# A change to a kernel

A Trainium2 kernel in Tile. Each change is traced through the code before it is run; then its result is given, and at the end why.

## The inputs

From the reference program:

~~~python
kernel_name = 'mk_conv_preact_d4_conv_nchw1024_54e504'
~~~

The reference program's inputs, by name, type and shape:

~~~text
x: float32 [1, 1024, 64, 64]
L0_conv_log_A: float32 [64]
L0_conv_dt_w: float32 [1, 64]
L0_conv_dt_b: float32 [1]
L0_conv_ln_w: float32 [64, 64]
L0_conv_ln_b: float32 [64, 64]
L1_conv_weight: float32 [1024, 1024]
L1_conv_bias: float32 [1024, 1]
L2_conv_in_proj_w: float32 [3072, 1024]
L2_conv_in_proj_b: float32 [3072]
L2_conv_dw_w: float32 [1024, 1, 3]
L2_conv_dw_b: float32 [1024]
L2_conv_dbc_w: float32 [34, 1024]
L2_conv_dbc_b: float32 [34]
L2_conv_A_log: float32 [2, 8]
L2_conv_Dparam: float32 [2]
L2_conv_mobius: float32 [2, 4]
L2_conv_out_proj_w: float32 [1024, 1024]
L2_conv_out_proj_b: float32 [1024]
L3_conv_weight: float32 [1024, 1024]
L3_conv_bias: float32 [1024, 1]
~~~

## The kernel

This version passes the check below. Parts that the changes do not touch are left out, as marked.

~~~python
from contextlib import ExitStack
import numpy as np
import concourse.bass as bass
import concourse.tile as tile
from concourse import mybir
from concourse.ap import dram_disjoint_views
from concourse._compat import with_exitstack
F32 = mybir.dt.float32
BF16 = mybir.dt.bfloat16
I32 = mybir.dt.int32
F32R = mybir.dt.float32r
AF = mybir.ActivationFunctionType
ALU = mybir.AluOpType
AX = mybir.AxisListType
PSUM = bass.MemoryType.PSUM
DRAM = bass.MemoryType.DRAM
P = 128
# ... lines 18 to 22 left out
FB = N // NB
# ... lines 24 to 40 left out
W1, WX, WR, WG, WO, W3 = range(6)
NW = 3
KH = CT // 2
OG = 2
NG = KH // OG
NP = NB // 2
# ... lines 47 to 63 left out
_CST = [("ident", P), ("fold", LC), ("same", P), ("upto", LC), ("far", LC), ("eye", LC), ("eye8", S),
        ("from", 1), ("to", NK), ("group", P), ("row", P),
        ("gx", NT), ("gy", NT), ("flip", 7)]
def _columns(spec):
    at, out = 0, {}
# ... lines 69 to 75 left out
def tile_net(ctx: ExitStack, tc: tile.TileContext, x, par_d, cst_d, w_d, w2_d, dbcw_d, out):
    nc = tc.nc
    const = ctx.enter_context(tc.tile_pool(name="const", bufs=1))
    psum = ctx.enter_context(tc.tile_pool(name="psum", bufs=2, space=PSUM))
# ... lines 80 to 82 left out
    dram = ctx.enter_context(tc.tile_pool(name="dram", bufs=1, space=DRAM))
# ... lines 84 to 89 left out
    s2_d = {m: dram.tile([7, 7, P, 2 * QO], F32, name=f"s2_{m}_d") for m in (WG, WO, W3)}
# ... lines 91 to 100 left out
        at = PAR[name].start + i
# ... lines 102 to 104 left out
    def load(nb, d):
        at = places.pop(0)
        places.append(at)
# ... lines 108 to 111 left out
    small = ctx.enter_context(tc.tile_pool(name="small", bufs=2))
    images = ExitStack()
    xpool = images.enter_context(tc.tile_pool(name="xres", bufs=1))
# ... lines 115 to 122 left out
    def finish_of(steps):
        while True:
            try:
                next(steps)
# ... lines 127 to 138 left out
    def moments(name, tiles, some=None, mv=None):
        if mv is None:
            mv = small.tile([P, 2, CT], F32, tag="gn_mv", name=f"{name}_mv")
        for i in range(len(tiles)) if some is None else some:
            nc.vector.bn_aggr(mv[:, :, i], stats[:, tiles[i]].rearrange("p a b -> p (a b)"))
        n = len(tiles)
        return mv if some is not None else (mv[:, 0, :n], mv[:, 1, :n])
# ... lines 146 to 148 left out
    def norm_steps(name, mean, var, n=CT, layernorm=False, finer=False):
# ... lines 150 to 171 left out
        scale = yield from rsqrt(v, n, f"{name}_r")
# ... lines 173 to 176 left out
    nc.vector.tensor_copy(src, cst[:, CST["from"]].to_broadcast([P, NK]))
# ... lines 178 to 180 left out
    with tc.tile_pool(name="spec", bufs=1) as sp:
        rows = sp.tile([NSPEC, DH + NF2], F32, name="spec")
        nc.gpsimd.memset(rows, 0.0)
        for at in (BF, CF):
# ... lines 185 to 188 left out
    sort_pool = tc.tile_pool(name="sort", bufs=1, side="right")
    sorts = sort_pool.__enter__()
# ... lines 191 to 195 left out
    def make_scores():
# ... lines 197 to 205 left out
        rs = yield from rsqrt(dd, HEADS, "mb")
# ... lines 207 to 266 left out
    def sort_work():
# ... lines 268 to 301 left out
            yield "take"
            nc.scalar.copy(new.rearrange("p c w -> p (c w)"), pt[:w, : 2 * rows])
        now, other = lines
        negate(now.rearrange("p c (u s l) -> p (c u) s l", s=2, l=2)[:, :, 1])
        for k in range(1, 13):
            if k > bits:
                t, t2 = turned_
                yield from turn_over(now, t)
                for bit in reversed(range(k - bits)):
                    yield "compare"
                    compare(t, t2, bit)
                    t, t2 = t2, t
                yield from turn_over(t, now)
            for bit in reversed(range(min(k, bits))):
                yield "compare"
                compare(now, other, bit)
                now, other = other, now
            if k + 1 < bits:
                v = now.rearrange("p c (u t s l) -> p (c u) t s l", t=2, s=2, l=2 ** k)
                negate(v[:, :, 0, 1])
                negate(v[:, :, 1, 0])
            elif k + 1 == bits:
                v = now.rearrange("p c (s l) -> p c s l", s=2)
                for s in range(2):
                    eng.tensor_scalar(v[:, :, s], v[:, :, s], flip[:, s : s + 1], None, ALU.mult)
            elif k < 12:
                i = k - bits + 2
                eng.tensor_scalar(now, now, flip[:, i : i + 1], None, ALU.mult)
        eng.tensor_copy(order_i, now[:, 1])
        yield "take"
        nc.gpsimd.dma_start(perm_d.rearrange("(a p) o -> a (p o)", p=P), order_i)
        yield "take"
        for h in range(HEADS):
            r0, full = h * LC + S, (NK - 1) * LT
            perm = perm_d[h * N : (h + 1) * N]
            for idx in (src, dst_):
                nc.gpsimd.dma_start(idx[r0 : r0 + LT, : NK - 1],
                                  perm[:full].rearrange("(k r) o -> r (k o)", r=LT))
                nc.gpsimd.dma_start(idx[r0 : r0 + N - full, NK - 1 :], perm[full:])
    coming = [None]
    def sort_on(quiet, n):
        while coming[0] is not None:
            was = coming[0]
            if was == "compare":
                if n == 0 or not quiet:
                    return
                n -= 1
            coming[0] = next(order, None)
            if was != "compare" or coming[0] != "compare":
                return
    def pause(n, first=None):
        yield first
        for _ in range(n - 1):
            yield
    def sum_weights(m, pool, dma, parts=2, lag=(0, 0)):
        half = KH * OG * P // parts
        for g, at in ((g, slice(i * half, (i + 1) * half)) for g in range(NG) for i in range(parts)):
            def t(name, src=None):
                w = pool.tile([P, half], F32, tag=f"s_{name}", name=f"s{m}_{g}_{name}_{at.start}", bufs=1)
                if src is not None:
                    dma.dma_start(w, src)
                return w
            a = [t(f"a{i}", w_d[m, g, i][:, at]) for i in range(4)]
            yield from pause(1 + lag[0])
            s3 = t("s3")
            nc.gpsimd.tensor_tensor(s3, a[0], a[2], ALU.subtract)
            nc.gpsimd.tensor_tensor(a[2], a[2], a[3], ALU.add)
            nc.gpsimd.tensor_tensor(a[0], a[2], a[0], ALU.subtract)
            nc.gpsimd.tensor_tensor(a[1], a[1], a[0], ALU.subtract)
            yield from pause(1 + lag[1], True)
# ... lines 372 to 407 stand in the diff
            tc.tile_pool(name="wsum0", bufs=1, side="right") as wsum0, \
            tc.tile_pool(name="l0", bufs=2) as l0, tc.tile_pool(name="ps0", bufs=2, space=PSUM) as ps0, \
            tc.manual_schedule(engines={E_.DVE, E_.Activation, E_.Pool, E_.PE, E_.SP}):
        NU, NI = CT // CH * 2, CT // CH * 2 * NPIECE
        low = {}
        def half(u):
            c, h = divmod(u, 2)
            return image[:, c * CH : (c + 1) * CH, :] if h else low[c]
        def bring(u):
            c, h = divmod(u, 2)
            if h == 0:
                low[c] = (lx if c in (1, 2) else lx2).tile([P, CH, HN], F32, tag="low", name=f"low{c}")
            nc.sync.dma_start(half(u), x[c * CH * P : (c + 1) * CH * P, h * HN : (h + 1) * HN].rearrange(
                "(ct p) n -> p ct n", p=P))
        def keep(c):
            return nc.sync.dma_start(x0_d[c * CH * P : (c + 1) * CH * P, :HN].rearrange(
                "(ct p) n -> p ct n", p=P), low[c])
        for u in (0, 1, 2, 3, 4, 5, 7):
            bring(u)
        negA0 = const.tile([P, 2], F32, name="negA0")
        nc.scalar.activation(negA0, par[:, PAR["logA"]], AF.Exp)
        nc.vector.tensor_scalar_mul(negA0, negA0, -1.0)
        negA = const.tile([P, S], F32, name="negA")
        nc.scalar.activation(negA, par[:, PAR["Alog"]], AF.Exp)
        nc.vector.tensor_scalar_mul(negA, negA, -1.0)
        dtm = l0.tile([P, T0, P], F32, name="dtm", bufs=1)
        for t in range(T0):
            nc.gpsimd.tensor_scalar(dtm[:, t, :], cst[:, CST["row"]], pcol("dtw", t), None, ALU.mult)
        carry = l0.tile([P, 2, T0], F32, name="carry", bufs=1)
        sum0 = l0.tile([P, CT, 2 * NPIECE], F32, name="sum0", bufs=1)
        sq0 = l0.tile([P, CT, 2 * NPIECE], F32, name="sq0", bufs=1)
        nc.vector.memset(sum0, 0.0)
        nc.vector.memset(sq0, 0.0)
        nmean0 = l0.tile([P, CT], F32, name="nmean0", bufs=1)
        def unit_stats(u, some):
            c, h = divmod(u, 2)
            for j in some:
                k, i = divmod(j, 4)
                nc.vector.bn_stats(stats[:, c * CH + k, 4 * h + i, :], half(u)[:, k, i * FB : (i + 1) * FB])
        norms = {}
        def norm_chunk(c):
            at = slice(c * CH, (c + 1) * CH)
            mean, var = moments(f"gn0_{c}", range(c * CH, c * CH + CH))
            nc.vector.tensor_copy(mean0[:, at], mean)
            nc.vector.tensor_scalar_mul(nmean0[:, at], mean, -1.0)
            norms[c] = yield from norm_steps(f"gn0_{c}", mean, var, CH, layernorm=True)
        xn, XT, PD, A, dt, PB = {}, {}, {}, {}, {}, {}
        def normalize(n):
            u, j = divmod(n, 4)
            q, k = divmod(j, CH)
            scale, bias = norms[u // 2]
            xn[n] = l0.tile([P, 2, TR, HW // 4], F32, tag=f"xn{k}", name=f"xn{n}")
            part = half(u)[:, k, :].rearrange("p (r a g w) -> p a g r w", r=TR, a=2, g=2)[:, q]
            nc.scalar.activation(xn[n], part, AF.Identity, bias=bias[:, k : k + 1], scale=scale[:, k : k + 1])
        def tile_in(u, t, k):
            v = xn[4 * u + CH * (t // 8) + k].rearrange("p g r w -> p (g r w)")
            return v.rearrange("p (g b j) -> p g j b", g=2, j=4)[:, t // 4 % 2, t % 4]
        def turn_in(i, share, tag="tp"):
            u, g = divmod(i, NPIECE)
            XT[i] = l0.tile([P, 4, CH * P], F32, tag="xt", name=f"xt{i}", bufs=10)
            for b in range(2):
                pt = (psum if tag == "tp" else ps0).tile([P, FB], F32, tag=tag, name=f"xpt{i}_{b}")
                for j in range(2):
                    t = 4 * g + 2 * b + j
                    for k in range(CH):
                        nc.tensor.transpose(pt[:, (CH * j + k) * P : (CH * j + k + 1) * P],
                                            tile_in(u, t, k), ident)
                for j in range(2):
                    at = (u % 2) * T0 + 4 * g + 2 * b + j
                    to, ps = XT[i][:, 2 * b + j, :], pt[:, j * CH * P : (j + 1) * CH * P]
# ... lines 478 to 517 left out
        def turn_back(i):
            PB[i] = []
            for k in range(CH):
                pb = ps0.tile([P, FB], F32, tag="pb", name=f"pb{i}_{k}")
                for j in range(4):
                    nc.tensor.transpose(pb[:, j * P : (j + 1) * P], XT[i][:, j, k * P : (k + 1) * P], ident)
                PB[i].append(pb)
# ... lines 525 to 533 left out
        def squares(u, j, g=None):
# ... lines 535 to 538 left out
            if g is None:
# ... lines 540 to 545 left out
        sums = (None for m in (W1, WX) for _ in sum_weights(m, wsum0, nc.gpsimd, lag=(1, 0)))
        LEAD = 7
        scores = make_scores()
        def score(n):
            for _ in range(n):
                next(scores, None)
# ... lines 552 to 554 left out
        chain = norm_chunk(0)
        for _ in range(3):
            next(chain)
            score(4)
        finish_of(chain)
# ... lines 560 to 563 left out
        turn_in(1, range(4), "pb")
        for _ in scores:
            pass
# ... lines 567 to 569 left out
        turn_in(3, (1, 3), "pb")
# ... lines 571 to 577 left out
        chain = norm_chunk(1)
        decay(0, 1)
        decay(0, 2)
        next(chain)
        normalize(5)
        turn_in(4, ())
        next(chain)
        row_dt(4)
        next(chain)
# ... lines 587 to 593 left out
        for i in range(NI):
# ... lines 595 to 599 left out
            if i == 0:
                finish_of(chain)
                chain = iter(())
# ... lines 603 to 617 left out
            for v, some in todo.get(i, ()):
                unit_stats(v, some)
            if i in (3, 11):
                chain = norm_chunk(2 if i == 3 else 3)
            next(chain, None)
# ... lines 623 to 631 left out
            next(sums, None)
        for _ in sums:
            pass
# ... lines 635 to 649 left out
    wpool = one_step.enter_context(tc.tile_pool(name="wts", bufs=5, reuse_waits="tile"))
    gemm.append(one_step.enter_context(tc.tile_pool(name="gemm", bufs=2, space=PSUM)))
    bpool = one_step.enter_context(tc.tile_pool(name="bsets", bufs=KH, reuse_waits="tile"))
# ... lines 653 to 655 left out
    def b_sets(B, make, quick=False, eng=None):
        def plain(name, row, col, upto=KH):
            B.setdefault(name, [])
            for k in range(len(B[name]), upto):
                t = b_tile(name, k, B["name"])
                make(t, row * KH + k, col)
                B[name].append(t)
# ... lines 663 to 690 left out
    def multiply(m, B, put, add, fine=False, begun=False):
        for g in range(NG):
# ... lines 693 to 697 left out
            def some(to, w, name, fresh, o, ks=range(KH)):
# ... lines 699 to 701 left out
            def product(to, i, name, fresh):
                w = weights(m, g, i)
                for o in range(OG):
                    some(to, w, name, fresh, o)
# ... lines 706 to 711 left out
            if begun and g == 0:
                a = banks(one, 1)
                wb, wa = weights(m, g, 1), weights(m, g, 0)
                for to, w, name, o, then in ((b, wb, "b21", 0, None), (b, wb, "b21", 1, True),
                                             (a, wa, "b11", 0, True), (a, wa, "b11", 1, "rest")):
                    some(to, w, name, True, o, range(2))
                    if then:
                        yield then
                for to, w, name, fn in ((b, wb, "b21", put), (a, wa, "b11", add)):
                    for o in range(OG):
                        some(to, w, name, True, o, range(2, KH))
                    out(fn, 0, 0, to)
                    yield
            else:
                yield from product(b, 1, "b21", True)
# ... lines 727 to 729 left out
                yield from product(a, 0, "b11", True)
# ... lines 731 to 733 left out
            yield from product(b, 6, "b22", True)
            out(put, 0, 1, b)
            yield
            yield from product(a, 4, "t2", False)
# ... lines 738 to 740 left out
            yield from product(b, 5, "t3", True)
            out(put, 1, 1, b)
            yield
            yield from product(a, 3, "t1", False)
# ... lines 745 to 747 left out
            yield from product(b, 2, "t4", False)
            out(add, 1, 0, b)
            yield
    last_B = [None]
    def run(pairs, mats, make, put, add, before=None, after=None, last_eng=None, fine=False, tell=False, B=None, begun=None, quick=False):
        def sets(i):
            B = begun if begun and i == 0 else {"name": f"{mats[0]}_{pairs[i]}"}
            def steps():
                if before is not None:
                    before(pairs[i])
                yield from b_sets(B, lambda t, ct, col: make(t, ct, 2 * pairs[i] + col), quick=quick or i == 0,
                                  eng=last_eng if i == len(pairs) - 1 else None)
            return B, steps()
        if B is None:
            B, steps = sets(0)
            for _ in range(5 if begun is None else 0):
                next(steps)
        else:
            steps = iter(())
        for i, pair in enumerate(pairs):
            late = steps
            nxt, steps = sets(i + 1) if i + 1 < len(pairs) else (None, iter(()))
            left = 7 * NG * len(mats)
            for m in mats:
                for half in multiply(m, B, lambda o, c, ps: put(m, o, 2 * pair + c, ps),
                                     lambda o, c, ps: add(m, o, 2 * pair + c, ps), fine, begun and i == 0):
                    if half:
                        yield True
                        if half == "rest":
                            for _ in range(5):
                                next(late)
                        continue
                    if tell:
                        yield False
                    left -= 1
                    next(steps if left < 5 else late, None)
                    yield
            if after is not None:
                after(pair)
            last_B[0], B = B, nxt
    def normed(norm):
        def make(t, ct, nb):
            scale, bias = norm[ct]
            nc.scalar.activation(t, X[nb][:, ct, :], AF.Identity, bias=bias, scale=scale)
        return make
    def pointwise(name, m, bias_name, order, src, dst):
        norm = {}
        columns(range(CT), finish_of(norm_steps(f"gn{name}", mean1, var1)), norm)
        def before(pair):
            for nb in (2 * pair, 2 * pair + 1):
                if X[nb] is None:
                    load(nb, src)
        def put(m, o, nb, ps):
            part = X[nb][:, o, :]
            nc.vector.scalar_tensor_tensor(part, ps, pcol(bias_name, o), part, ALU.add, ALU.add)
        def add(m, o, nb, ps):
            part = X[nb][:, o, :]
            nc.vector.tensor_tensor(part, ps, part, ALU.add)
            take_stats(nb, o)
        def after(pair):
            for nb in (2 * pair, 2 * pair + 1):
                save(nb, dst)
        yield from run(order, [m], normed(norm), put, add, before, after, quick=True)
    sum_pool = tc.tile_pool(name="sums", bufs=1, side="right")
    sum1 = sum_pool.__enter__()
    def forget(pairs):
        for pair in pairs:
            X[2 * pair] = X[2 * pair + 1] = None
    EARLY, LATE = [0, 1], [2, 3]
    forget(EARLY)
    order = sort_work()
    coming[0] = next(order)
# ... lines 820 to 826 stand in the diff
            sort_on(not busy, (0, 0, 0, 0, 3, 2, 1, 2, 1, 3, 3, 3, 0, 0)[i % 14])
            if i == last - 6:
                chain = norm_steps("gn2a", *moments("gn2a", FIRST), len(FIRST), finer=True)
            elif last - 6 < i < last - 1:
                next(chain)
            elif i == last - 1:
                columns(FIRST, finish_of(chain), norm2)
                mv2 = moments("gn2b", SECOND, range(2))
                name = f"{WX}_{EARLY[0]}"
                begun = {"name": name, **{b: [b_tile(b, k, name) for k in range(2)] for b in ("b21", "b11")}}
                for b, row in (("b21", 1), ("b11", 0)):
                    for k in range(2):
                        normed(norm2)(begun[b][k], row * KH + k, 2 * EARLY[0])
        for _ in sums:
            pass
    sum_pool.__exit__(None, None, None)
    def before2(pair):
# ... lines 844 to 851 stand in the diff
        rg_pools.append(at)
        part[o, nb] = at.tile([P, FB], F32, tag="rg", name=f"rg{o}_{nb}")
        nc.scalar.copy(part[o, nb], ps)
    def add2b(m, o, nb, ps):
        r = part.pop((o, nb))
        nc.vector.tensor_tensor(r, ps, r, ALU.add)
        silus.append((o, nb, r))
    def activate(n, dma=nc.sync):
        for o, nb, r in silus[:n]:
            nc.scalar.activation(r, r, AF.Silu, bias=pcol("bin", CT + o))
        for o, nb, r in silus[:n]:
            dma.dma_start(res_d[o * P : (o + 1) * P, nb * FB : (nb + 1) * FB], r)
        del silus[:n]
    with tc.tile_pool(name="l2a", bufs=2) as pa, tc.tile_pool(name="l2a2", bufs=1) as pa2, \
            tc.tile_pool(name="ps2a", bufs=1, space=PSUM) as psa:
        NV = P + HEADS * NF
        both = pa.tile([P, CT, NV], F32, name="both", bufs=1)
        row = pa2.tile([P, TPB, HEADS, NF2], F32, name="row", bufs=1)
        carry = pa.tile([P, CT, 2], F32, name="carry", bufs=1)
        end = pa.tile([P, CT], F32, name="end", bufs=1)
        xs, done, accs = {}, {}, {}
        dbcb = par[:, PAR["dbcb"]]
        def tok_rows(t0, q, n, c0, h):
            return tok_d[h * N + t0 : h * N + t0 + q * P, c0 : c0 + n].rearrange("(q p) c -> p q c", p=P)
        def conv(o, nb):
            side = nb % 2
            xo = xs[o]
            n = f"{o}_{nb}"
            cv = psa.tile([P, FB], F32, tag="cv", name=f"cvp{n}", bufs=2)
            if side == 1:
                nc.vector.tensor_copy(carry[:, o, :], xo[:, 2 * FB :])
            at = side * FB
            nc.scalar.activation(cv, xo[:, at : at + FB], AF.Identity, bias=pcol("dwb", o),
                                 scale=pcol("dww", 3 * o))
            for t in (1, 2):
                nc.vector.scalar_tensor_tensor(cv, xo[:, at + t : at + t + FB], pcol("dww", 3 * o + t), cv,
                                               ALU.mult, ALU.add)
            if nb == NB - 1:
                e = end[:, o : o + 1]
                nc.vector.tensor_scalar(e, xo[:, 2 * FB : 2 * FB + 1], pcol("dww", 3 * o), pcol("dwb", o),
                                        ALU.mult, ALU.add)
                nc.vector.scalar_tensor_tensor(e, xo[:, 2 * FB + 1 :], pcol("dww", 3 * o + 1), e,
                                               ALU.mult, ALU.add)
            return o, nb, cv
        def turn(o, nb, cv):
            pair, side = divmod(nb, 2)
            h, c0 = o // KH, (o % KH) * P
            t0 = nb * FB - 1
            n = f"{o}_{nb}"
            xt = pa.tile([P, TPB, NV], F32, tag="xt", name=f"l2xt{n}", bufs=3)
            for q0 in (0, 2):
                pt = ps_tp(f"l2pt{n}_{q0}")[:, : 2 * NV]
                for q in range(2):
                    nc.tensor.matmul(pt[:, q * NV : (q + 1) * NV], cv[:, (q0 + q) * P : (q0 + q + 1) * P],
                                     both[:, o, :], start=True, stop=True)
                nc.scalar.copy(xt[:, q0 : q0 + 2, :].rearrange("p q c -> p (q c)"), pt)
            if pair not in accs:
                accs[pair] = pa.tile([P, 2 * TPB + 1, HEADS * NF], F32, tag="acc", name=f"acc{pair}", bufs=2)
            acc = accs[pair][:, side * TPB : (side + 1) * TPB, :]
            old = acc if nb in done else dbcb.unsqueeze(1).to_broadcast([P, TPB, HEADS * NF])
            done[nb] = True
            nc.gpsimd.tensor_tensor(acc, xt[:, :, P:], old, ALU.add)
            xt = xt[:, :, :P]
            if nb == 0:
                nc.sync.dma_start(tok_d[h * N : h * N + P - 1, c0 : c0 + P], xt[1:, 0, :])
                nc.sync.dma_start(tok_rows(t0 + P, TPB - 1, P, c0, h), xt[:, 1:, :])
            else:
                nc.sync.dma_start(tok_rows(t0, TPB, P, c0, h), xt)
        def put2a(m, o, nb, ps):
            pair, side = divmod(nb, 2)
            if side == 0:
# ... lines 923 to 927 left out
            nc.scalar.copy(xs[o][:, 2 + side * FB : 2 + (side + 1) * FB], ps)
        CONVS = 2
        have, ready, due, due2, due3, made = set(), [], [], [], [], []
        def add2a(m, o, nb, ps):
            pair, side = divmod(nb, 2)
            part = xs[o][:, 2 + side * FB : 2 + (side + 1) * FB]
# ... lines 934 to 936 left out
            if side == 0:
                ready.append((o, nb))
                if (o, nb + 1) in have:
                    ready.append((o, nb + 1))
            elif (o, nb - 1) in have:
                ready.append((o, nb))
# ... lines 943 to 950 left out
        def follow_on():
            for o, nb, ps in made:
                cv = pa.tile([P, FB], F32, tag="cv", name=f"cv{o}_{nb}", bufs=4)
                nc.scalar.activation(cv, ps, AF.Silu)
                due2.append((o, nb, cv))
            made[:] = []
        def finish(pair):
            n = 2 * TPB
            yield
            acc = accs[pair].rearrange("p b (h f) -> p b h f", h=HEADS)
            if pair == NP - 1:
                nc.vector.memset(acc[:, n], 0.0)
                nc.scalar.activation(end, end, AF.Silu)
                pe = ps_tp("end_pt")
                nc.tensor.transpose(pe[:CT, :P], end, ident)
                et = pa.tile([CT, P], F32, name="end_t", bufs=1)
                nc.scalar.copy(et, pe[:CT, :P])
                for h in range(HEADS):
                    nc.sync.dma_start(tok_d[h * N + N - 1 : h * N + N, :DH].rearrange("a (b c) -> (a b) c", c=P),
                                      et[h * KH : (h + 1) * KH, :])
                pz = ps_tp("end_dbc")
                for o in range(CT):
                    nc.tensor.matmul(pz[:1, : HEADS * NF], end[:, o : o + 1], both[:, o, P:], start=(o == 0), stop=(o == CT - 1))
                nc.vector.tensor_tensor(accs[pair][:1, n], pz[:1, : HEADS * NF], dbcb[:1], ALU.add)
                n += 1
            def t(name):
                w = pa.tile([P, 2 * TPB + 1, HEADS], F32, tag=f"sp_{name}", name=f"sp_{name}{pair}", bufs=1)
                return w[:, :n]
            f = acc[:, :n]
            v, m, e, u, d = t("v"), t("m"), t("e"), t("u"), t("d")
            lots = [(0, TPB, row), (TPB, TPB, row)]
            if pair == NP - 1:
                lots = [(0, TPB, row), (TPB, 3, spare[0]), (TPB + 3, n - TPB - 3, spare[1])]
            def split(b0, q, to, at, c):
                for h in range(HEADS):
                    x = f[:, b0 : b0 + q, h, c : c + S].unsqueeze(2).to_broadcast([P, q, 2, S])
                    parts = to[:, :q, h, at : at + KW].rearrange(
                        "p b (a c) -> p b a c", c=HS)[:, :, :, h * S : (h + 1) * S]
                    hi, lo = parts[:, :, HI[at]], parts[:, :, LO[at]]
                    nc.vector.tensor_scalar(hi.bitcast(I32), x.bitcast(I32), 12, 12, ALU.logical_shift_right,
                                            ALU.logical_shift_left)
                    nc.vector.tensor_tensor(lo, x, hi, ALU.subtract)
            nc.vector.tensor_copy(v, f[:, :, :, 0])
            nc.vector.tensor_scalar(m, v, 0.0, None, ALU.max)
            nc.scalar.activation(e, v, AF.Abs)
            nc.scalar.activation(e, e, AF.Exp, scale=-1.0)
            for i, lot in enumerate(lots):
                if i == 0 or lot[2] is not row:
                    split(*lot, CF, 1 + S)
            nc.vector.tensor_scalar(u, e, 1.0, None, ALU.add)
            nc.vector.tensor_scalar(d, u, -1.0, None, ALU.add)
            nc.vector.tensor_tensor(d, e, d, ALU.subtract)
            nc.vector.reciprocal(v, u)
            nc.vector.tensor_tensor(d, d, v, ALU.mult)
            nc.scalar.activation(u, u, AF.Ln)
            nc.vector.tensor_tensor(u, u, d, ALU.add)
            nc.vector.tensor_tensor(u, u, m, ALU.add)
            nc.vector.tensor_tensor(f[:, :, :, 1 : 1 + S], f[:, :, :, 1 : 1 + S],
                                    u.unsqueeze(3).to_broadcast([P, n, HEADS, S]), ALU.mult)
            for i, (b0, q, to) in enumerate(lots):
                if i and to is row:
                    yield
                    yield
                    split(b0, q, to, CF, 1 + S)
                split(b0, q, to, BF, 1)
                nc.vector.tensor_copy(to[:, :q, :, DT], u[:, b0 : b0 + q])
                t0 = pair * 2 * FB + b0 * P - 1
                full = min(q, 2 * TPB - b0)
                for h in range(HEADS):
                    dma = nc.gpsimd if h and pair == NP - 1 else nc.sync
                    if t0 < 0:
                        dma.dma_start(tok_d[h * N : h * N + P - 1, DH:], to[1:, 0, h, :])
                        dma.dma_start(tok_rows(t0 + P, q - 1, NF2, DH, h), to[:, 1:q, h, :])
                    else:
                        dma.dma_start(tok_rows(t0, full, NF2, DH, h), to[:, :full, h, :])
                    if full < q:
                        dma.dma_start(tok_d[h * N + N - 1 : h * N + N, DH:], to[:1, full, h, :])
        forget(LATE)
        with tc.manual_schedule(engines={E_.DVE, E_.PE, E_.Pool, E_.Activation}):
# ... lines 1030 to 1036 stand in the diff
                    n = len(SECOND)
                    if chain is None:
                        moments("gn2b", SECOND, range(2, 4), mv2)
                        chain = norm_steps("gn2b", mv2[:, 0, :n], mv2[:, 1, :n], n, finer=True)
                        turns = 0
                    turns += 1
                    if turns < 3:
                        next(chain), next(chain)
                    else:
                        columns(SECOND, finish_of(chain), norm2)
                if half:
                    if coming[0] == "take":
# ... lines 1049 to 1054 stand in the diff
                    follow_on()
                if half is not None:
                    continue
                i += 1
# ... lines 1059 to 1068 stand in the diff
            def next_units(upto):
                nonlocal given
                if given < upto:
                    given += 1
                    next(units, None)
            while ready or due or due2 or due3:
                follow()
                next_units(8)
                next_units(8)
                follow_on()
                next_units(8)
                activate(len(silus))
            spare = []
            for i in range(2):
                w = pa.tile([P, 2 + 2 * FB], F32, tag="xs", name=f"row{i}", bufs=4)[:, : 3 * HEADS * NF2]
                nc.gpsimd.memset(w, 0.0)
# ... lines 1085 to 1094 stand in the diff
        for g in (*G2, *B2[0], *B2[1]):
            nc.gpsimd.memset(g.bitcast(F32), 0.0)
        eye8 = cst[:KW, CST["eye8"]]
        turn = cst[:, CST["ident"].start : CST["fold"].stop]
        rows, decay_, steps_ = {}, {}, {}
        y_views = dram_disjoint_views(y_d[:, :], 4)
        def gather(k):
            rows[k] = g = pgat.tile([P, DH + NF2], F32, tag="g", name=f"g{k}")
            nc.gpsimd.indirect_dma_start(
                out=g[:, :], out_offset=None, in_=tok_d[:, :],
                in_offset=bass.IndirectOffsetOnAxis(ap=src[:, k : k + 1], axis=0),
            )
        def step_sums(k):
            steps_[k] = ds = pb.tile([P, LC], F32, tag="ds", name=f"ds{k}")
            nc.scalar.activation(ds, cst[:, CST["upto"]], AF.Identity, scale=rows[k][:, DH + DT : DH + DT + 1])
        def turn_rows(k):
            pr = ps_tp(f"pr{k}")
            R, BC, D = pr[:, :LC], pr[:, LC : LC + P + LC], pr[:, 2 * LC + P : 3 * LC + P]
            nc.tensor.matmul(BC, rows[k][:, DH + CF : DH + CF + 2 * KW], turn, start=True, stop=True)
            nc.tensor.matmul(R, cst[:, CST["same"]], steps_.pop(k), start=True, stop=True)
            return R, BC, D
        def spread_decay(k, R, BC, D):
            bts, cd = B2[k % 2]
            nc.vector.tensor_copy(bts[:KW], BC[KW:, :P])
            cj = pb.tile([P, 1], F32, tag="cj", name=f"cj{k}")
            nc.vector.scalar_tensor_tensor(D, R, 1.0, cst[:, CST["eye"]], ALU.mult, ALU.mult,
                                           accum_out=cj)
            nc.vector.scalar_tensor_tensor(D, R, cj, cst[:, CST["far"]], ALU.subtract, ALU.max)
            E = decay_[k] = pb.tile([P, S, LC], F32, tag="E", name=f"E{k}")
            nc.vector.tensor_tensor(E, D.unsqueeze(1).to_broadcast([P, S, LC]),
                                    negA.unsqueeze(2).to_broadcast([P, S, LC]), ALU.mult)
            nc.vector.tensor_tensor(cd[:KW], BC[:KW, P:].unsqueeze(1).to_broadcast([KW, S, LC]),
                                    eye8.unsqueeze(2).to_broadcast([KW, S, LC]), ALU.mult)
        def cross(k):
            bts, cd = B2[k % 2]
            pg = psb.tile([P, FB], F32, tag="g", name=f"pg{k}")
            nc.tensor.matmul(pg, bts, cd.rearrange("p s t -> p (s t)"), start=True, stop=True)
            return pg
        def weigh(k, pg):
            E = decay_.pop(k)
            Ef = E.rearrange("p s t -> p (s t)")
            nc.vector.tensor_tensor(Ef, Ef, pg, ALU.mult)
            K = pg[:, :LC]
            nc.vector.tensor_reduce(K, E.rearrange("p s t -> p t s"), AX.X, ALU.add)
            for h in range(HEADS):
                at = slice(h * LC, (h + 1) * LC)
                nc.vector.tensor_tensor(G2[k % 2][at, at], K[at], diag[at], ALU.add)
        def apply(k):
            py = psb.tile([P, FB], F32, tag="y", name=f"py{k}")
            nc.tensor.matmul(py, G2[k % 2], rows[k][:, :DH], start=True, stop=True)
            if k + 1 < NK:
                for h in range(HEADS):
                    nc.scalar.copy(rows[k + 1][h * LC : h * LC + S, :DH], py[h * LC : h * LC + S])
            y = rows.pop(k)[:, :DH]
            nc.scalar.copy(y, py)
            return y
        def scatter(k, y):
            nc.gpsimd.indirect_dma_start(
# ... lines 1153 to 1159 stand in the diff
                gather(k)
            while given < first:
                next_units(total)
                if len(silus) > 3:
                    activate(4)
            step_sums(0)
            for k in range(-1, NK + 1):
                upto = first + (k + 2) * (total - first) // (NK + 2)
                if 4 < k + 5 < NK:
                    gather(k + 5)
                turned = turn_rows(k + 1) if k + 1 < NK else None
                if k > 0:
                    weigh(k - 1, pgs.pop(k - 1))
                if turned is not None:
                    spread_decay(k + 1, *turned)
                if k + 2 < NK:
                    step_sums(k + 2)
                next_units(upto)
                y = apply(k - 1) if k > 0 else None
                if 0 <= k < NK:
                    pgs[k] = cross(k)
                if k + 1 < NK:
                    nc.scalar.activation(decay_[k + 1], decay_[k + 1], AF.Exp)
                if y is not None:
                    scatter(k - 1, y)
                next_units(upto)
                if given // 2 % 14 != 12:
                    next(sums, None)
                if len(silus) > 3:
                    activate(4)
            while given < total:
                next_units(total)
            next(units, None)
            while silus:
                activate(4, nc.gpsimd)
            for _ in sums:
                pass
    rg_pool.__exit__(None, None, None)
    one_step.close()
    images.close()
    wq = ctx.enter_context(tc.tile_pool(name="wq", bufs=10, reuse_waits="tile"))
    xq = ctx.enter_context(tc.tile_pool(name="xq", bufs=4, reuse_waits="tile"))
    bq = ctx.enter_context(tc.tile_pool(name="bq", bufs=13, reuse_waits="tile"))
    tq = ctx.enter_context(tc.tile_pool(name="tq", bufs=2, reuse_waits="tile"))
    yq = ctx.enter_context(tc.tile_pool(name="yq", bufs=2, reuse_waits="tile"))
    pq = ctx.enter_context(tc.tile_pool(name="pq", bufs=2, space=PSUM))
    JOB, HALVES = 49, {"C": (0, 0), "Q": (1, 1), "V": (1, 0)}
    def two_steps(jobs, norm2):
        kinds = [kind for kind, _, _ in jobs]
        turning = kinds.index("last")
        orders = [ORDER_B if kind == "out" else ORDER_A for kind in kinds]
        orders[turning - 1 : turning + 1] = ORDER_C, ORDER_D
        norm3 = {}
        at = {}
        held = {}
        inner = {}
        bank = {}
        def then(slot, f):
            at.setdefault(slot, []).append(f)
        def tile_of(j, name):
            if (j, name) not in held:
                held[j, name] = bq.tile([P, KH, FB], F32, tag="b", name=f"q{name}_{jobs[j][1]}_{jobs[j][2]}")
            return held[j, name]
        def piece(t, row, col):
            return t[:, 2 * row : 2 * row + 2, col * QB : (col + 1) * QB]
        def rows_of(d, row, nb, k0=0, n=KH):
            r0 = (row * KH + k0) * P
            return d[r0 : r0 + n * P, nb * FB : (nb + 1) * FB].rearrange("(k p) n -> p k n", p=P)
        def fetch(d, pair, row, col, key):
            held[key] = t = xq.tile([P, KH, FB], F32, tag="x", name="x" + "_".join(map(str, key)))
# ... lines 1230 to 1268 left out
        def next_norm(s0):
            for row, slot, after, last in ((0, 44, (4, 4, 5, 5), 5), (1, 56, (3, 3, 4, 4), 5)):
# ... lines 1271 to 1274 left out
                def go_on(steps=steps):
                    next(steps[0])
# ... lines 1277 to 1282 left out
        def plan(j):
# ... lines 1284 to 1290 left out
            if kind != "out":
                for name, row, col, slot, when in (
                        (("b11", 0, 0, -7, 1), ("b12", 0, 1, -3, 2), ("b21", 1, 0, 6, 12), ("b22", 1, 1, 8, 14))
                        if order is ORDER_D else
                        (("b11", 0, 0, -25, -14), ("b12", 0, 1, -14, -3), ("b21", 1, 0, -10, -1), ("b22", 1, 1, 1, 8))):
                    on(slot, fetch, src_d, pair, row, col, (j, "x", name))
                    for k in range(KH):
                        on(when + (k // 2 if when in (1, 12) and order is ORDER_D else k), fill, j, name, row, col, k)
# ... lines 1299 to 1301 left out
                if order is ORDER_D:
# ... lines 1303 to 1308 left out
            if order is ORDER_C:
# ... lines 1310 to 1317 left out
            if order is not ORDER_D:
                at[s0 + late[3][0]].insert(0, lambda: alias("t4", "b22" if order is ORDER_C else "t2"))
# ... lines 1320 to 1325 left out
            q0 = 7 * max(order.index("P5"), order.index("P7") if order is ORDER_D else 0)
            for row, col, slot in ((0, 0, 3), (1, 1, 9), (1, 0, 11), (0, 1, 13)) if order is ORDER_C else ():
# ... lines 1328 to 1330 left out
            for row, col, slot, both in ((0, 0, 3, False), (1, 1, 8, False), (1, 0, 10, True),
                                         (0, 1, 12, False)) if order is not ORDER_C else ():
# ... lines 1333 to 1353 left out
            if kind == "last":
                c0 = 7 if order is ORDER_D else 0
# ... lines 1356 to 1402 left out
        def emit(j, outer, kind, row, col, ps):
# ... lines 1404 to 1418 left out
            if outer == "P7" and orders[j] is ORDER_C:
# ... lines 1420 to 1449 left out
        for slot in range(min(at), max(max(at), end + 6) + 1):
# ... lines 1451 to 1459 left out
    with tc.manual_schedule(engines={E_.DVE, E_.PE, E_.Pool, E_.Activation}):
        two_steps([job for pair in range(NP) for job in (("gate", WG, pair), ("out", WO, pair))]
                  + [("last", W3, pair) for pair in range(NP)], norm2)
# ... lines 1463 to 1470 left out
def _constants():
# ... lines 1472 to 1482 left out
    c[:, CST["from"]] = HEADS * N + np.where(r < S, h * S + r, HEADS * S)
# ... lines 1484 to 1494 left out
def kernel(**inputs):
    import concourse.bacc as _bacc
    from concourse.bass_utils import run_bass_kernel_spmd as _run
# ... lines 1498 to 1543 left out
~~~

## The check

Each version is built for the chip and then run in the instruction-level simulator with its race detector on. The run must end, and the outputs must be finite and agree with the reference within bounds. A version can fail by a data race, a semaphore race, a deadlock, NaN or inf, wrong values, a read of memory that it has not written, or a refusal by the build. The simulator fills memory that was never written with NaN and refuses most reads of bytes that still belong to an earlier tile. Tile gives a tile its slot at its first write; tiles of one tag take their slots in the order in which the code first writes them, while other ready work may be reordered; a deadlock over slots is found when the kernel is built. The race detector takes semaphore waits and drains, with what follows from them, as order. Queue order serves between TensorE's matmuls and transposes, except in the row-tile case below; on another engine it does not order a compute instruction's write after an earlier compute instruction's read, whatever the distance. It also counts as data races, when nothing orders them, two engines on one PSUM bank and 32-partition quadrant, reads included; two matmuls from different row tiles of one tiling mode into one bank and quadrant; and two Pool instructions in which different Q7 cores both read or both write the same 16 partitions, the cores being counted from each operand's start partition. A wait on an engine's compute instruction covers its earlier compute instructions. Most reads of SBUF or PSUM bytes last written under another tensor's name are refused, padding included.

## Change 1, to the kernel above

~~~diff
--- before.py
+++ after.py
@@ -372,36 +372,40 @@
             for d, w in zip(s_d[m][g], (a[2], a[0], s3, a[1])):
                 dma.dma_start(d[:, at], w)
             yield
-    def sum_weights2(m, pool, dma, width=P, lag=(0, 0)):
+    def sum_weights2(m, pool, dma, width=P, gaps=(3, 2, 0, 2, 1), split=False):
         eng = nc.gpsimd
         def sub(out, a, b):
             eng.tensor_tensor(out, a, b, ALU.subtract)
+        def rest(n, busy=None):
+            if n:
+                yield from pause(n, busy)
         for c in range(2 * QO // width):
             at = slice(c * width, (c + 1) * width)
             w = pool.tile([P, 7, 4, width], F32, tag="s2", name=f"s2_{m}_{c}", bufs=1)
             for i, block in ((0, 0), (1, 1), (2, 3), (5, 2)):
                 dma.dma_start(w[:, i], w2_d[m - NW, 4 * block : 4 * block + 4, :, at].rearrange("j p e -> p j e"))
-            yield from pause(1 + lag[0])
+            yield from rest(gaps[0])
             eng.tensor_tensor(w[:, 3], w[:, 5], w[:, 2], ALU.add)
             sub(w[:, 5], w[:, 0], w[:, 5])
+            if split:
+                yield True
             sub(w[:, 4], w[:, 3], w[:, 0])
             sub(w[:, 6], w[:, 1], w[:, 4])
-            if lag[1] is not None:
-                yield from pause(1 + lag[1], True)
+            yield from rest(gaps[1], True)
             for j, block in enumerate((0, 1, 3)):
                 dma.dma_start(s2_d[m][3:, j, :, at].rearrange("i p e -> p i e"), w[:, 3:, block])
-            if lag[1] is None:
-                yield True
+            yield from rest(gaps[2])
             a11, a12, a21, a22 = (w[:, :, j] for j in range(4))
             eng.tensor_tensor(a22, a21, a22, ALU.add)
             sub(a21, a11, a21)
+            if split:
+                yield True
             sub(a11, a22, a11)
             sub(a12, a12, a11)
-            if lag[1] is not None:
-                yield from pause(1 + lag[1], True)
+            yield from rest(gaps[3], True)
             for j, v in ((3, a22), (4, a11), (5, a21), (6, a12)):
                 dma.dma_start(s2_d[m][:, j, :, at].rearrange("i p e -> p i e"), v)
-            yield
+            yield from rest(gaps[4])
     mean0 = const.tile([P, CT], F32, name="mean0")
     with tc.issue_after(exp_ln.ins), tc.tile_pool(name="l0x", bufs=2) as lx, \
             tc.tile_pool(name="l0x2", bufs=1) as lx2, \
@@ -820,7 +824,7 @@
     norm2, last = {}, NP * NG * 7 - 1
     FIRST, SECOND = ([row * KH + g * OG + o for row in range(2) for o in range(OG)] for g in range(NG))
     sums = (busy for f in (sum_weights(WR, sum1, nc.scalar, lag=(1, 1)),
-                               sum_weights2(WG, sum1, nc.scalar, lag=(2, 1))) for busy in f)
+                               sum_weights2(WG, sum1, nc.scalar)) for busy in f)
     with tc.manual_schedule(engines={E_.DVE, E_.PE, E_.Pool, E_.Activation}):
         for i, _ in enumerate(pointwise("l1", W1, "b1", [3, 2] + EARLY, x0_d, x1_d)):
             busy = next(sums, None) if i % 14 < 13 else None
@@ -844,8 +848,9 @@
         for nb in (2 * pair, 2 * pair + 1):
             if X[nb] is None:
                 load(nb, x1_d)
-    rg_pool = tc.tile_pool(name="l2r", bufs=4)
-    rg_pools = [rg_pool.__enter__()]
+    rg_pools = []
+    sumx_pool = tc.tile_pool(name="sumx", bufs=1, side="right")
+    sumx = sumx_pool.__enter__()
     part, silus = {}, []
     def put2b(m, o, nb, ps):
         at = rg_pools.pop(0)
@@ -1030,7 +1035,8 @@
             nc.sync.dma_start(both[:, :, P:], dbcw_d)
             nc.gpsimd.tensor_copy(both[:, :, :P], ident.unsqueeze(1).to_broadcast([P, CT, P]))
             nc.gpsimd.memset(row, 0.0)
-            ends, i, chain = iter(()), -1, None
+            ends, i, chain, quiet = iter(()), -1, None, False
+            sums = sum_weights2(WO, sumx, nc.sync, 64, (2, 1, 1, 1, 1), split=True)
             for half in run(EARLY + LATE, [WX], normed(norm2), put2a, add2a, before2,
                             last_eng=nc.vector, fine=True, tell=True, begun=begun):
                 if len(norm2) < CT:
@@ -1049,6 +1055,8 @@
                         sort_on(True, 0)
                     if due3:
                         turn(*due3.pop(0))
+                    if quiet:
+                        next(sums, None)
                 elif half is False:
                     turned = bool(due3)
                     follow()
@@ -1059,10 +1067,20 @@
                 if i > 14 and i % 14 == 4:
                     ends = finish(i // 14 - 1)
                 next(ends, None)
+                some = (0, 0, 0, 1, 3, 1, 0, 2, 0, 2, 3, 3, 0, 0)[i % 14]
                 if coming[0] != "turn" or not turned:
-                    sort_on(True, (0, 0, 0, 1, 3, 1, 0, 2, 0, 2, 3, 3, 0, 0)[i % 14])
+                    sort_on(True, some)
+                quiet = i > 1 and (some == 0 or coming[0] is None)
+                if quiet:
+                    next(sums, None)
             while coming[0] is not None:
                 sort_on(True, 1)
+            for _ in sums:
+                pass
+            sumx_pool.__exit__(None, None, None)
+            sort_pool.__exit__(None, None, None)
+            rg_pool = tc.tile_pool(name="l2r", bufs=6, side="right")
+            rg_pools.append(rg_pool.__enter__())
             forget(EARLY)
             units = run([3, 2] + EARLY, [WR], normed(norm2), put2b, add2b, before2, fine=True, B=last_B[0])
             total, first, given = NP * 2 * NG * 7, 13, 0
@@ -1085,10 +1103,9 @@
                 spare.append(w.rearrange("p (b h c) -> p b h c", b=3, h=HEADS))
             for _ in finish(NP - 1):
                 pass
-    sort_pool.__exit__(None, None, None)
-    with tc.tile_pool(name="l2g", bufs=8) as pgat, tc.tile_pool(name="l2b", bufs=2) as pb, tc.tile_pool(name="l2r2", bufs=6) as prg, tc.tile_pool(name="l2h", bufs=1) as ph, \
+    with tc.tile_pool(name="l2g", bufs=8) as pgat, tc.tile_pool(name="l2b", bufs=2) as pb, tc.tile_pool(name="l2r2", bufs=4) as prg, tc.tile_pool(name="l2h", bufs=1) as ph, \
             tc.tile_pool(name="ps2b", bufs=1, space=PSUM) as psb:
-        rg_pools[:] = [prg] * 6 + rg_pools * 4
+        rg_pools[:] = rg_pools * 2 + [prg] * 4 + rg_pools * 4
         G2 = [ph.tile([P, P], F32, name=f"G{i}") for i in range(2)]
         B2 = [(ph.tile([MW, P], F32R, name=f"bts{i}"), ph.tile([MW, S, LC], F32R, name=f"cd{i}"))
               for i in range(2)]
@@ -1153,7 +1170,7 @@
                 out=y_views[k % len(y_views)][:, :], out_offset=bass.IndirectOffsetOnAxis(ap=dst_[:, k : k + 1], axis=0),
                 in_=y, in_offset=None,
             )
-        sums = (None for m in (WO, W3) for _ in sum_weights2(m, ph, nc.sync, 64, lag=(1, None)))
+        sums = (None for _ in sum_weights2(W3, ph, nc.sync, 64, (2, 2, 1, 2, 1)))
         pgs = {}
         with tc.manual_schedule(engines={E_.DVE, E_.PE, E_.Pool, E_.Activation}):
             for k in range(5):
~~~

### Trace

1. The hunks in order.
 - `sum_weights2`: `lag` becomes five `gaps` plus `split`. It touches the `s2` tile, `w2_d` and `s2_d[m]`.
 - The WG call drops `lag=(2, 1)` and takes the default gaps.
 - Pool `l2r` (4 slots, left side) is no longer opened there. `rg_pools` starts empty and a one-slot right-side pool `sumx` opens.
 - A WO weight sum with width 64 on `nc.sync` is created right before the WX loop.
 - It is advanced on `quiet` trips, both in the `half` branch and at the trip end.
 - After the loop it is drained, `sumx` and `sort` are closed, and `l2r` opens on the right with 6 slots.
 - `l2r2` goes from 6 slots to 4, and `rg_pools` gets a new order.
 - The final `sums` covers W3 only.

2. Do the default gaps change WG? The old `lag=(2, 1)` gave `pause(3)`, `pause(2, True)`, no yield between, `pause(2, True)`, then one bare yield. The new (3, 2, 0, 2, 1) gives `rest(3)`, `rest(2, True)`, nothing for 0 because of `if n:`, `rest(2, True)`, `rest(1)`. `pause(1)` yields `first=None` once, like the bare `yield`. The sequences are identical, `busy` flags included.

3. Order of values inside `sum_weights2`. The arithmetic is untouched; `split` only adds yields between two `sub` calls. After `w[:, 3]` and `w[:, 5]`, the later reads of `w[:, 3]`, `w[:, 0]` and `w[:, 1]` stay in the same Pool sequence. Could an instruction placed in the gap touch `w`? The only caller that puts other work there is the loop around it, and `w` is local to the generator. Operands are SBUF fp32 tiles from partition 0 with all 128 partitions, so each Q7 core keeps its own 16. Pool with SBUF sources and output is legal.

4. WO sum, chunk by chunk. Width 64 gives `w` of 7·4·64·4 = 7168 bytes per partition, one slot. Four loads write indices 0, 1, 2 and 5 of `w`; adds then write 3 and 5, followed by 4 and 6. Every one of the seven indices is written before `w[:, 3:, block]` is stored. The column step writes `a22, a21, a11, a12` after the stores of blocks 0, 1, 3.
 Do those in-place writes overtake the earlier stores, which read blocks 0, 1 and 3 of indices 3 to 6? They touch the same tile, so Tile tracks the write after the read and emits the wait. The next chunk's load needs the slot back after the last stores. Those stores precede it in the code and wait only on earlier Pool work, so no cycle forms: load, then Pool, then store, then load.

5. Is a Pool wait able to close a cycle through SP? Pool is manually ordered, SP is not among the engines of `tc.manual_schedule(engines={E_.DVE, E_.PE, E_.Pool, E_.Activation})`. A Pool add waits for a `nc.sync` load issued earlier in code, which needs only input `w2_d` and a slot released by earlier stores. Every edge points back in program order.

6. Names in the loop. `quiet` is `False` before the first trip, so the `half` branch at i = -1 reads a defined value. `some` is set at each full trip: for i = 0, `some = 0`, but `i > 1` keeps `quiet` false. At i = 2, `some = 0`, `quiet` is true and one `next(sums, None)` runs. At i = 3, `some = 1`, so `quiet` holds only once the sort is over. On the last trip the value no longer matters, because `for _ in sums: pass` drains the rest. The earlier `sums` (WR, WG) was already drained by its own `for _ in sums` before `sum_pool.__exit__`. Rebinding the name therefore loses nothing.

7. Is the sort really over when `sort_pool.__exit__` runs? `while coming[0] is not None: sort_on(True, 1)` loops until the generator returns None, so `order_i` and its DMAs have been traced. The `perm_d` reads and the `src`/`dst_` writes follow within the same generator. `src` is first written before the `sort` pool opens, so it does not live there. Later `gather` reads `src` and `tok_d`. `finish(NP - 1)` uses `accs`, `end`, `spare` and `row`, from `pa`/`pa2`. No printed line reads a `sorts` tile after this point. The new `l2r` tiles may take the old sort bytes; their first write, `nc.scalar.copy(part[o, nb], ps)`, is ordered after the release of tiles there.

8. Stack order on the right side. `sort` is lowest, then `sums` (closed), then `sumx`. The new code exits `sumx`, then `sort`, then opens `l2r`: last in, first out. The left side now has no `l2r` between `one_step` and `l2a`. `rg_pool.__exit__` still comes before `one_step.close()`, and its side holds nothing above it.

9. Space. While sorting: 8192 bytes of `l2r` go, 7168 of `sumx` come, so the phase shrinks. In the gather phase, 4·2048 + 6·2048 = 20480 before, and 6·2048 + 4·2048 = 20480 now. The W3 `s2` tile in `ph` keeps its size. Between them, at the tail of `l2a`, 12288 bytes replace 8192 plus the sort pool. The sort pool's tiles are in lines left out, so that total cannot be formed; it grows only if that pool is under 4096 bytes.

10. `rg_pools` rotation. `put2b` pops the first entry and appends it. `units` is created after `rg_pools.append(rg_pool.__enter__())`, so no pop happens before it.
 In `l2a` the list has one pool, now with 6 slots. A reuse there reaches back six tiles instead of four, which is a weaker demand on `activate`.
 `total = NP * 2 * NG * 7` covers 2·NP column blocks; `run` over NP pairs gives NP·7·NG products, so each product takes two steps. Eight steps are thus four products. The printed ones put `b21` and `b22`, two tiles each: tiles 0 to 3.

11. After that the list is `l2r`×2, `l2r2`×4, `l2r`×4. Tiles 4 and 5 take the two unused `l2r` slots, 6 to 9 the four `l2r2` slots, 10 to 13 the slots of tiles 0 to 3. Then 14 and 15 take `l2r` slots again. Every reuse is exactly ten tiles back. The old order, four `l2r` then six `l2r2` then four `l2r`, also gave ten.
 Suppose a hidden `put` in the fourth product makes it six tiles in `l2a`. Then the next two reuse tiles 0 and 1 at distance six. These get their `add` in product 2 and are silued by `activate(len(silus))` at the end of a loop trip, before the switch. So no slot is demanded before its release is in the code.

12. W3 and the consumers. `s2_d[WO]` is now written whole in `l2a`, `s2_d[W3]` in the gather phase; both precede `two_steps`. W3's chunk takes 2+2+1+2+1 = 8 steps, where WO and W3 took 4 each; the total stays the same and the tail `for _ in sums` drains it. W3's first load waits for nothing of WO: another pool, another `s2_d` entry.

13. Weighing. The riskiest new access is the write of `l2r` tiles over bytes of the closed `sort` and `sumx` pools in the midst of a manual schedule. It is closed by `while coming[0] is not None` and `for _ in sums` ahead of the exits, with Tile's release tracking. The slot rotation keeps a distance of ten. What remains open is the unseen sort pool size and the builder's handling of a pool opened inside the schedule. Neither shows a fault in the printed lines, so the version is expected to pass.

Verdict before the run: it passes the check (chance of passing: 85 in 100).

### Result

The version passed the check. It also gave the right result on a Trainium2 chip.

## Why change 1 passed

A near version deadlocked:

~~~text
DeadlockException: Deadlock detected!
Tile rg4_7_6936 (needed by I-6937, InstTensorCopy from kernel.py::859) is waiting for a slot of tag 'rg' of pool 'l2r' (bufs=4); all of that tag's slots are held by rg0_7_6730, rg1_7_6732, rg4_6_6770, rg5_6_6772.
Tile w2_1_5_7285 (needed by I-7286, InstDMACopy from kernel.py::693) is waiting for a slot of tag 'w' of pool 'wts' (bufs=5); all of that tag's slots are held by w2_0_2_6962, w2_1_0_7086, w2_1_1_7012, w2_1_4_7230, w2_1_6_7139.
Tile s2_5_1_7404 (needed by I-7405, InstDMACopy from kernel.py::386) is waiting for a slot of tag 's2' of pool 'l2h' (bufs=1); all of that tag's slots are held by s2_5_0_6989.
[cut]
~~~

From that version to this one:

~~~diff
--- before.py
+++ after.py
@@ -1080,5 +1080,5 @@
             sumx_pool.__exit__(None, None, None)
             sort_pool.__exit__(None, None, None)
-            rg_pool = tc.tile_pool(name="l2r", bufs=4, side="right")
+            rg_pool = tc.tile_pool(name="l2r", bufs=6, side="right")
             rg_pools.append(rg_pool.__enter__())
             forget(EARLY)
@@ -1104,7 +1104,7 @@
             for _ in finish(NP - 1):
                 pass
-    with tc.tile_pool(name="l2g", bufs=8) as pgat, tc.tile_pool(name="l2b", bufs=2) as pb, tc.tile_pool(name="l2r2", bufs=6) as prg, tc.tile_pool(name="l2h", bufs=1) as ph, \
+    with tc.tile_pool(name="l2g", bufs=8) as pgat, tc.tile_pool(name="l2b", bufs=2) as pb, tc.tile_pool(name="l2r2", bufs=4) as prg, tc.tile_pool(name="l2h", bufs=1) as ph, \
             tc.tile_pool(name="ps2b", bufs=1, space=PSUM) as psb:
-        rg_pools[:] = rg_pools * 4 + [prg] * 6
+        rg_pools[:] = rg_pools * 2 + [prg] * 4 + rg_pools * 4
         G2 = [ph.tile([P, P], F32, name=f"G{i}") for i in range(2)]
         B2 = [(ph.tile([MW, P], F32R, name=f"bts{i}"), ph.tile([MW, S, LC], F32R, name=f"cd{i}"))
~~~

The risk is the `rg` tag: a tile of `l2r` needs a slot before its holder's `add` and Silu store have come. The near message pins the count. `rg4_7` waits while `rg0_7`, `rg1_7`, `rg4_6` and `rg5_6` hold all four slots, so `rg0_6` and `rg1_6` had already been released. That fits six tiles put before `rg_pools[:]` is reset; the lines that put `rg4_6` and `rg5_6` are left out. With `bufs=4` and `rg_pools * 4 + [prg] * 6`, the seventh tile, `rg4_7`, was sent back to the full `l2r`. The waits on `w` and `s2` in the message likely follow from that.

Here `bufs=6` gives those six tiles a slot each, and `rg_pools * 2 + [prg] * 4 + rg_pools * 4` sends tiles 6 and 7 (from 0) to the slots of tiles 0 and 1, already stored by `activate(len(silus))`. Tiles 8 to 11 take the four `l2r2` slots, and 12 and 13 reuse tiles 2 and 3, ten back. The 20480 bytes of both pools stay the same.

The deciding rule, from the message and the tag discipline: first writes in code order must each find a slot whose release does not depend on later work that is held behind that write. A simulator pass settles nothing about the chip; the chip run is reported right.

The trace in hindsight. Step 11's second paragraph decided it: six tiles in `l2a`, the next two reusing tiles 0 and 1, already silued. The near message fits that case, so its first paragraph miscounts. "Tiles 4 and 5 take the two unused `l2r` slots": they do, but in `l2a`, before the list is reset. "6 to 9 the four `l2r2` slots, 10 to 13 the slots of tiles 0 to 3": tiles 6 and 7 take the slots of 0 and 1, 8 to 11 the `l2r2` slots, and 12 and 13 the slots of 2 and 3. "Every reuse is exactly ten tiles back": tiles 6 and 7 reach back six. "The old order ... also gave ten": with four slots, tiles 4 and 5 reached back four. Step 13's "keeps a distance of ten" repeats the error, and it ranked reuse of the `sort` bytes above the slots. Step 10's "tiles 0 to 3" rested on left-out puts. The pass settles the doubts on the sort pool's size and on opening a pool inside the schedule.

To carry over. When a change resizes a rotating tile pool and reorders the list that feeds it, count the tiles put before the switch and check that each later tile lands on a slot whose release is already in the code. Left-out puts make the count conditional, so trace both cases.
